# A change to a kernel

A Trainium2 kernel in raw Bass. Each change is traced through the code before it is run; then its result is given, and at the end why.

## The inputs

From the reference program:

~~~python
kernel_name = 'mk_adaln_d1_jaxref_r4_df1b01'
~~~

The reference program's inputs, by name, type and shape:

~~~text
L0_attn_x: float32 [4, 2048, 512]
L0_attn_Wqkv: float32 [1536, 512]
L0_attn_bqkv: float32 [1536]
L0_attn_Wo: float32 [512, 512]
L0_attn_bo: float32 [512]
L0_ffn_gate_weight: float32 [128, 512]
L0_ffn_gate_up_proj: float32 [48, 384, 512]
L0_ffn_down_proj: float32 [48, 512, 192]
L0_ffn_old_to_new: int32 [128]
L0_c: float32 [4, 512]
L0_wmod: float32 [512, 3072]
~~~

## The kernel

This version passes the check below. Parts that the changes do not touch are left out, as marked.

~~~python
from contextlib import ExitStack
import numpy as np
import concourse.bass as bass
from concourse import mybir
F32 = mybir.dt.float32
F32R = mybir.dt.float32r
BF16 = mybir.dt.bfloat16
I32 = mybir.dt.int32
ALU = mybir.AluOpType
ACT = mybir.ActivationFunctionType
AX = mybir.AxisListType
P = 128
NB, T, C, H, HD = 4, 2048, 512, 16, 32
KT = C // P
CH = 512
NCH = T // CH
TPC = CH // P
NT = T // P
GH = P // HD
NG = H // GH
NTOK = NB * T
NOLD, NEW, TOPK = 128, 48, 8
# ... lines 23 to 27 left out
SCALE = float(HD) ** -0.5
# ... lines 29 to 32 left out
K_ID, K_NEG, K_U, K_ONE = 0, 128, 640, 768
K_I48, K_A16, K_B16, K_P1, K_BD, K_DUM, K_T4 = 896, 944, 960, 976, 977, 985, 1001
K_MH = 1005
K_MT = 1009
NK = 1265
ONE = 1
def constants():
    k = np.zeros((P, NK), np.float32)
    p = np.arange(P)
# ... lines 42 to 45 left out
    k[:, K_I48:K_I48 + NEW] = np.arange(NEW)
# ... lines 47 to 51 left out
    k[:, K_T4:K_T4 + TPC] = np.arange(TPC)
    k[:, K_MT:K_MT + P] = NEG
    k[:, K_MT + P:K_MT + 2 * P] = np.where(p[:, None] > p[None, :], NEG, 0.0)
    k[:, K_MH:K_MH + TPC] = -0.5
    return k
def rope_tables():
    d = np.arange(HD // 2, dtype=np.float32)
    theta = np.power(np.float32(10000.0), (-np.power(np.float32(2.0), d) / np.float32(HD)).astype(np.float32)).astype(np.float32)
    pos = np.arange(1, T + 1, dtype=np.float32)
# ... lines 61 to 63 left out
    return (np.tile(np.concatenate([cos, cos]), (GH, 1)),
            np.tile(np.concatenate([-sin, sin]), (GH, 1)))
def plan():
    tiles = [(qb, c, min(CH, (qb + 1) * P - c * CH)) for qb in range(NT) for c in range(qb // TPC + 1)]
    units = []
    for j in range(NCH):
        units += [(j, kb, 0, False) for kb in range(0, TPC * j, 2)]
        units += [(j, TPC * j, 0, True), (j, TPC * j + 2, 2 * P, True)]
# ... lines 72 to 100 stand in the diff
    def begin(self, n):
        self.base, self.k = n * self.per, 0
    def link(self, ins, passed=None):
# ... lines 104 to 106 left out
        if passed is not None:
            self.eng.sem_inc(passed, 1)
    def end(self):
        assert self.k == self.per, self.k
def adaln_block(nc, x, wqkv, bqk, bv, wo, bo, cT, wmod, gwT, o2n_col, o2n_row, wgu, wdn, cos, sin, kst, out):
    with ExitStack() as ctx:
        sems = []
        def sem(name, bumped=True):
            s = ctx.enter_context(nc.semaphore(name))
            if bumped:
                sems.append(s)
            return s
# ... lines 119 to 122 left out
        otd = dram("otd", [NB, NG, P, T])
        table = dram("table", [NROW, ROW])
        idxd = dram("idxd", [2, NEW * 256], I32)
        at = [0]
        def place(name, shape, dt):
            size = int(np.prod(shape[1:])) * (2 if dt == BF16 else 4)
            t = nc.alloc_sbuf_tensor_at(name, shape, dt, offset=BASE + at[0])
            at[0] += (size + 63) // 64 * 64
            return t
        BASE = (nc.sbuf_base + 63) // 64 * 64
        K = place("consts", [P, NK], F32)
        hT = place("hT", [P, KT, T], F32)
# ... lines 135 to 156 left out
        at[0] = PHASE
        cs = place("cs", [P, 2, T], F32)
        W = place("W", [P, KT, 3 * P], F32)
        bqg = place("bqg", [P, 2], F32)
        bvg = place("bvg", [P, P], F32)
# ... lines 162 to 175 stand in the diff
        at[0] = PHASE
# ... lines 177 to 181 left out
        at[0] = PHASE
# ... lines 183 to 210 left out
        at[0] = PHASE
# ... lines 212 to 226 left out
        PS = ctx.enter_context(nc.psum_tensor("PS", [P, 8, 512], F32))
        S1 = [PS[:, 0], PS[:, 1]]
        S2 = [PS[:, 2:4], PS[:, 4:6]]
        O = [PS[:, 6], PS[:, 7]]
# ... lines 231 to 252 left out
        varC_ready = sem("varC_ready")
# ... lines 254 to 263 stand in the diff
        q_hi = sem("q_hi")
        q_lo = sem("q_lo")
        qk_in = [sem("qk_in0"), sem("qk_in1")]
# ... lines 267 to 272 stand in the diff
        pv_done = sem("pv_done")
        o_rec = sem("o_rec")
        o_norm = sem("o_norm")
        den_inv = sem("den_inv")
        ot_ready = sem("ot_ready")
        ot_out = sem("ot_out")
# ... lines 279 to 316 left out
        d_ps = sem("d_ps")
        wv_ready = sem("wv_ready")
        z_ready = sem("z_ready")
        scat = sem("scat", False)
        ENGINES = 5
        LOADED = 6 * 16
        def wait_apart(eng, sem, value):
            eng.wait_ge(sem, value if sem in (scat, *xg_in) else ONE + value)
            eng.sem_inc(passed, 1)
        def meet(eng, n):
            eng.sem_inc(passed, 1)
# ... lines 328 to 331 left out
        def _(sp):
            for s in sems:
                sp.sem_inc(s, ONE)
# ... lines 335 to 345 left out
            with sp.Fori(0, NB) as b:
                meet(sp, 3 * b + 1)
                with sp.Fori(0, NCH // 2) as jj:
                    for u in range(2):
                        wait_apart(sp, xhat_ready, TPC * (NCH * b + 2 * jj))
                        sp.dma_start(xin[:, u], x[b, 2 * jj + u].rearrange("(t p) c -> p t c", p=P)).then_inc(x_in[u], 16)
# ... lines 352 to 380 stand in the diff
                for i, m in ((0, GA), (2, CB1), (3, SB)):
                    sp.dma_start(rows[:, i], modd[b, m * C:(m + 1) * C].partition_broadcast(P)).then_inc(rows_in, 16)
                with sp.Fori(0, NCH) as j:
# ... lines 384 to 386 left out
                    for g in range(NG):
                        sp.dma_start(otc[:, g], otd[b, g, :, bass.ds(j * CH, CH)]).then_inc(c_in, 16)
                    sp.dma_start(xc[:, :, :], x[b, j].rearrange("(t p) c -> p t c", p=P)).then_inc(c_in, 16)
                    wait_apart(sp, x1_ready, ci + 1)
                    sp.dma_start(out[bass.ds(ci * CH, CH), :].rearrange("(t p) c -> p t c", p=P), x1[:, :, :]).then_inc(c_out, 16)
                    wait_apart(sp, h2_ready, ci + 1)
                    sp.dma_start(table[bass.ds(ci * CH, CH), 0:C].rearrange("(t p) c -> p t c", p=P), h2[:, :, :]).then_inc(c_out, 16)
                    wait_apart(sp, n_sb, ci + 1)
                    sp.dma_start(table[bass.ds(ci * CH, CH), C:ROW].rearrange("(t p) c -> p t c", p=P), gN[:, :, :]).then_inc(g_out, 16)
# ... lines 396 to 398 left out
            wait_apart(sp, slots_sb, 1)
# ... lines 400 to 420 stand in the diff
            nc.gpsimd.memset(tot[:, :], 0.0)
            nc.gpsimd.memset(Racc[:, :, :], 0.0)
            with pool.Fori(0, NB) as b:
                meet(pool, 3 * b + 1)
                with pool.Fori(0, NCH) as j:
                    wait_apart(pool, var_ready, NCH * b + j + 1)
                    nc.gpsimd.tensor_tensor(rsA[:, :], rsA[:, :], K[:, K_MH:K_MH + TPC], ALU.pow).then_inc(rs_done, 1)
                meet(pool, 3 * b + 2)
                nc.gpsimd.memset(QK[3 * HD:3 * HD + 1, :, 1, :].bitcast(F32), 1.0).then_inc(ones_set, 1)
# ... lines 430 to 450 stand in the diff
                wait_apart(pool, gabo, b + 1)
                with pool.Fori(0, NCH) as j:
                    ci = NCH * b + j
                    pool.wait_ge(c_in, ONE + 80 * (ci + 1))
                    nc.gpsimd.tensor_tensor(xc[:, :, :], xc[:, :, :], rows[:, 1:2].broadcast_to([P, TPC, C]), ALU.add).then_inc(xg_ready, 1)
# ... lines 456 to 465 stand in the diff
                    pool.indirect_dma_start(GBr[:, u, f, :], None, gbd[:, :],
                                            bass.IndirectOffsetOnAxis(ap=it[:, u, 1, f:f + 1], axis=0)).then_inc(xg_in[u], 16)
            def scatter(ee, u, first=False):
                for f in range(2):
                    wait_apart(pool, z_ready, 4 * ee + 2 * u + f + 1)
                    if not (first and f == 0):
# ... lines 472 to 488 stand in the diff
        @block.scalar
        def _(act):
            act.wait_ge(consts_in, ONE + 96)
            nc.scalar.activation(ce[:, :, :], csT[:, :, :], ACT.Exp, scale=-1.0).then_inc(silu_e, 1)
            with act.Fori(0, NB) as b:
                meet(act, 3 * b + 1)
                with act.Fori(0, NCH) as j:
                    ci = NCH * b + j
                    act.wait_ge(hT_ps, ONE + ci + 1)
                    for ct in range(KT):
# ... lines 499 to 528 stand in the diff
                    for t in range(TPC):
                        act.wait_ge(t_ps, ONE + TPC * ci + t + 1)
                        nc.scalar.activation(h2T[:, :, t * P:(t + 1) * P], PS[:, 2].rearrange("p (c q) -> p c q", c=KT), ACT.Copy).then_inc(t_sb, 1)
# ... lines 532 to 534 left out
                    nc.scalar.activation(gT[:, :, :], PS[:, 2].rearrange("p (c q) -> p c q", c=TPC), ACT.Copy).then_inc(gt_sb, 1)
                    act.wait_ge(gt_ps, ONE + 2 * ci + 2)
                    nc.scalar.activation(mTb[:, :, :], PS[:, 2].rearrange("p (c q) -> p c q", c=TPC), ACT.Copy).then_inc(gt_sb, 1)
            meet(act, 3 * NB + 1)
            def xt_copy(n):
                for i in range(2):
                    act.wait_ge(xt_ps, ONE + 2 * n + i + 1)
                    act.wait_ge(gu_ps, ONE + 2 * n)
                    nc.scalar.activation(XT[:, i], PS[:, i, 0:2 * CAP].rearrange("p (k s) -> p k s", k=2), ACT.Copy).then_inc(xt_sb, 1)
# ... lines 544 to 553 left out
        def _(pe):
            mm = nc.tensor.matmul
            pe.wait_ge(cs_ready, ONE + 1)
            for m in range(6):
                for k in range(KT):
                    last = mm(PS[0:NB, m], csT[:, k, :], wm[:, k, m * C:(m + 1) * C], start=k == 0, stop=k == KT - 1)
                last.then_inc(mod_ps, 1)
            pe.wait_ge(mod_done, ONE + 1)
            for i in range(2 * KT):
# ... lines 563 to 569 stand in the diff
                    ci = NCH * b + j
                    pe.wait_ge(hT_sb, ONE + KT * ci)
                    for t in range(TPC):
                        pe.wait_ge(xhat_ready, ONE + TPC * ci + t + 1)
                        for ct in range(KT):
                            last = nc.tensor.transpose(PS[:, ct, t * P:(t + 1) * P], xhat[:, t, ct * P:(ct + 1) * P], ident)
# ... lines 576 to 612 stand in the diff
                            u = step[2]
                            j, kb, q0, diag = UNITS[u]
                            n = NU * h + u
                            if u == 0:
# ... lines 617 to 639 stand in the diff
                    ci = NCH * b + j
                    pe.wait_ge(c_in, ONE + 80 * (ci + 1))
                    for t in range(TPC):
                        pe.wait_ge(y_used, ONE + TPC * ci + max(t - 1, 0))
                        for k in range(KT):
                            last = mm(PS[:, t % 2], otc[:, k, t * P:(t + 1) * P], wot[:, k, :], start=k == 0, stop=k == KT - 1)
# ... lines 646 to 710 left out
            def down(n, u, ee):
                pe.wait_ge(h_ready, ONE + n + 1)
                for f in range(2):
                    pe.wait_ge(z_ready, ONE + 2 * n)
                    for q in range(2):
                        last = mm(PS[0:HALF, 4 + f, :], hb[:, q, f * HALF:(f + 1) * HALF], Wd[:, u, q, :], start=q == 0, stop=q == 1)
                    last.then_inc(d_ps, 1)
# ... lines 718 to 732 left out
        def _(dve):
# ... lines 734 to 740 left out
            v.tensor_tensor(csT[:, :, :], csT[:, :, :], ce[:, :, :], ALU.mult).then_inc(cs_ready, 1)
# ... lines 742 to 751 left out
            for m in range(6):
# ... lines 753 to 756 left out
                elif m in (GA, GB):
# ... lines 758 to 761 left out
                    if m == GB:
                        v.tensor_tensor(dst, dst, sgn[:, :], ALU.mult).then_inc(mod_done, 1)
                    else:
                        pre.link(v.tensor_tensor(dst, dst, sgn[:, :], ALU.mult))
# ... lines 766 to 768 left out
            pre.link(v.tensor_copy(modc[:, :, :].rearrange("p b k -> p k b"), PS[:, 6, 0:2 * KT * NB].rearrange("p (k b) -> p k b", b=NB)))
# ... lines 770 to 776 stand in the diff
                    for u in range(2):
# ... lines 778 to 786 left out
                        v.tensor_scalar(rsA[:, :], mvA[:, :, 1], EPS, None, ALU.add).then_inc(var_ready, 1)
                        dve.wait_ge(rs_done, ONE + ci + 1)
                        dve.wait_ge(hT_ps, ONE + ci)
                        for t in range(TPC):
                            last = v.tensor_scalar(xhat[:, t, :], xin[:, u, t, :], mvA[:, t, 0:1], rsA[:, t:t + 1], ALU.subtract, ALU.mult)
                            last.then_inc(xhat_ready, 1)
# ... lines 793 to 822 stand in the diff
                                                       accum_out=part[:, qb, cc:cc + 1]).then_inc(s1_free, 1)
                            else:
# ... lines 825 to 835 stand in the diff
                            nn = NCH * h + j
# ... lines 837 to 848 stand in the diff
                    ci = NCH * b + j
                    c.begin(ci)
                    dve.wait_ge(c_out, ONE + 32 * ci)
                    for t in range(TPC):
                        dve.wait_ge(y_ps, ONE + TPC * ci + t + 1)
                        v.tensor_tensor(x1[:, t, :], PS[:, t % 2], rows[:, 0], ALU.mult).then_inc(y_used, 1)
                    dve.wait_ge(y_used, ONE + TPC * (ci + 1))
                    dve.wait_ge(xg_ready, ONE + ci + 1)
                    v.tensor_tensor(x1[:, :, :], x1[:, :, :], xc[:, :, :], ALU.add).then_inc(x1_ready, 1)
# ... lines 858 to 864 left out
                    v.tensor_scalar(rsC[:, :], mvC[:, :, 1], EPS, None, ALU.add).then_inc(varC_ready, 1)
# ... lines 866 to 876 left out
                    v.tensor_tensor(key[:, :, :], key[:, :, :], lmx[:, :].unsqueeze(2).broadcast_to([P, TPC, NOLD]), ALU.subtract).then_inc(key_ready, 1)
# ... lines 878 to 890 left out
                    v.tensor_tensor(ex[:, :, :], ex[:, :, :], gs[:, :].unsqueeze(2).broadcast_to([P, TPC, NOLD]), ALU.mult).then_inc(g_ready, 1)
# ... lines 892 to 919 left out
                    v.tensor_tensor(Racc[:, :, :].rearrange("p (b g) c -> p b (g c)", g=2), Racc[:, :, :].rearrange("p (b g) c -> p b (g c)", g=2),
                                    PS[:, 5:8], ALU.add).then_inc(r_sb, 1)
# ... lines 922 to 933 left out
            d.link(v.tensor_tensor(emp[:, :, :], emp[:, :, :], K[:, K_DUM:K_DUM + 16].unsqueeze(1).broadcast_to([P, 6, 16]), ALU.mult))
            d.link(v.tensor_tensor(tok1[:, :, :], tok1[:, :, :], emp[:, :, :], ALU.add))
            d.link(v.tensor_scalar(sidx[:, 0], tok1[:, :, :], 1.0, None, ALU.subtract))
            d.link(v.tensor_scalar(sidx[:, 1], sidx[:, 0], 11, None, ALU.logical_shift_right))
# ... lines 938 to 944 stand in the diff
                    g2 = PS[0:HALF, 2, 0:2 * CAP].rearrange("p (k s) -> p k s", k=2)
                    u2 = PS[0:HALF, 3, 0:2 * CAP].rearrange("p (k s) -> p k s", k=2)
                    dve.wait_ge(e_ready, ONE + e + 1)
                    ch.link(v.tensor_scalar(e1[:, :, :], e1[:, :, :], 1.0, None, ALU.add))
                    ch.link(v.reciprocal(e1[:, :, :], e1[:, :, :]))
                    ch.link(v.tensor_tensor(e1[:, :, :], e1[:, :, :], g2, ALU.mult))
                    dve.wait_ge(gu_ps, ONE + 2 * e + 2)
                    dve.wait_ge(d_ps, ONE + 2 * e)
                    v.tensor_tensor(hb[:, :, :], e1[:, :, :], u2, ALU.mult).then_inc(h_ready, 1)
# ... lines 954 to 968 stand in the diff
    def rows_first(w, n):
        return w.reshape(-1, P, n).transpose(1, 0, 2)
    w3 = np.asarray(L0_attn_Wqkv).reshape(3, NG, P, KT, P)
    b3 = np.asarray(L0_attn_bqkv).reshape(3, NG, P)
# ... lines 973 to 1002 left out
~~~

## The check

Each version is built for the chip and then run in the instruction-level simulator with its race detector on. The run must end, and the outputs must be finite and agree with the reference within bounds. A version can fail by a data race, a semaphore race, a deadlock, NaN or inf, wrong values, a read of memory that it has not written, or a refusal by the build. The simulator fills memory that was never written with NaN and refuses most reads of bytes that still belong to an earlier tile.

## Change 1, to the kernel above

~~~diff
--- before.py
+++ after.py
@@ -72,29 +72,44 @@
     return tiles, units
 TILES, UNITS = plan()
 NTILE, NU = len(TILES), len(UNITS)
-NS1 = GH * (NTILE + 1)
 NS2 = GH * NU
-PER_UNIT = 3
-def schedule():
-    out = [("max", 0, i) for i in range(NTILE)] + [("row", 0)]
-    late = []
+NPROJ = 3 * NCH
+FIRST_USES = NPROJ + NTILE + 1
+GROUP_USES = NPROJ + GH * (NTILE + 1)
+BATCH_USES = FIRST_USES + (NG - 1) * GROUP_USES + (GH - 1) * (NTILE + 1)
+LOADED_AT = 3
+def opening():
+    out = []
+    for j in range(NCH):
+        out += [("proj", 2 * j), ("proj", 2 * j + 1), ("rope", j), ("vproj", j), ("sum", j), ("split", j)]
+    return out + [("max", 0, i) for i in range(NTILE)] + [("row", 0)]
+def attention(more):
+    out, values = [], []
     for h in range(GH):
-        left = [("max", h + 1, i) for i in range(NTILE)] + [("row", h + 1)] if h + 1 < GH else []
+        beside = [[] for _ in range(NU)]
+        if more and h == 2:
+            for j in range(NCH):
+                beside[4 * j + 1].append(("proj", 2 * j))
+                beside[4 * j + 2] += [("proj", 2 * j + 1), ("rope", j)]
+                beside[4 * j + 4].append(("sum", j))
+                beside[min(4 * j + 5, NU - 1)].append(("split", j))
+        if more or h + 1 < GH:
+            for i in range(NTILE):
+                beside[LOADED_AT + i * (NU - LOADED_AT) // NTILE].append(("max", h + 1, i))
+            beside[NU - 1].append(("row", h + 1))
         for u in range(NU):
             out.append(("score", h, u))
-            out += left[:PER_UNIT]
-            left = left[PER_UNIT:]
-            out += late
-            late = []
-            if u:
-                out.append(("value", h, u - 1))
-                if UNITS[u][0] != UNITS[u - 1][0]:
-                    late.append(("norm", h, UNITS[u - 1][0]))
-            elif h:
-                out.append(("value", h - 1, NU - 1))
-                late.append(("norm", h - 1, NCH - 1))
-        assert not left
-    return out + late + [("value", GH - 1, NU - 1), ("norm", GH - 1, NCH - 1)]
+            fill = beside[u]
+            half = (len(fill) + 1) // 2
+            out += fill[:half] + values[:1] + fill[half:] + values[1:]
+            values = [("value", h, u, 0), ("value", h, u, 1)]
+            if u == NU - 1 or UNITS[u + 1][0] != UNITS[u][0]:
+                values.append(("norm", h, UNITS[u][0]))
+    if more:
+        out += [("vproj", 0)] + values + [("vproj", j) for j in range(1, NCH)]
+    else:
+        out += values
+    return out
 class Chain:
     def __init__(self, eng, sem, per):
         self.eng, self.sem, self.per = eng, sem, per
@@ -162,14 +177,12 @@
         part = place("part", [P, NT, NCH], F32)
         mx = place("mx", [P, NT], F32)
         mT = place("mT", [NT, P], F32R)
-        QK = place("QK", [P, GH, 2, T], F32R)
-        st = place("st", [P, 2, 4, CH], F32R)
+        QK = place("QK", [P, 2, 2, T], F32R)
+        st = place("st", [P, 4, T], F32R)
         V = place("V", [P, NT, GH, 2 * HD], F32)
         den = place("den", [P, T], F32)
         ot = place("ot", [P, T], F32)
-        at_pr = at[0]
         Pr = place("Pr", [P, 4, 2, CH], F32)
-        at[0] = at_pr
         qraw = place("qraw", [P, 2, CH], F32)
         qs = place("qs", [P, 2, CH], F32)
         t1 = place("t1", [P, 2, CH], F32)
@@ -254,10 +267,6 @@
         rsC_done = sem("rsC_done")
         w_in = sem("w_in")
         ones_set = sem("ones_set")
-        qk_ps = sem("qk_ps")
-        v_ps = sem("v_ps")
-        v_sb = sem("v_sb")
-        q_raw = sem("q_raw")
         q_shuf = sem("q_shuf")
         rope_mul = sem("rope_mul")
         rope_add = sem("rope_add")
@@ -267,6 +276,7 @@
         s1_ready = sem("s1_ready")
         s1_free = sem("s1_free")
         max_all = sem("max_all")
+        mt_ready = sem("mt_ready")
         mrow_in = sem("mrow_in")
         s2_ready = sem("s2_ready")
         exp_done = sem("exp_done")
@@ -352,29 +362,43 @@
                 meet(sp, 3 * b + 2)
                 sp.dma_start(cs[:, 0], cos).then_inc(w_in, 16)
                 sp.dma_start(cs[:, 1], sin).then_inc(w_in, 16)
-                with sp.Fori(0, NG) as g:
-                    gi = 4 * b + g
-                    wait_apart(sp, v_ps, NCH * gi)
-                    wait_apart(sp, v_sb, NCH * gi)
-                    wait_apart(sp, q_raw, 2 * NCH * gi)
+                def weights(g):
                     sp.dma_start(W[:, :, :], wqkv[g]).then_inc(w_in, 16)
                     sp.dma_start(bqg[:, :], bqk[g]).then_inc(w_in, 16)
                     sp.dma_start(bvg[:, :], bv[g].partition_broadcast(P)).then_inc(w_in, 16)
+                def stacks(gi, h):
+                    own = slice(h % GH * HD, (h % GH + 1) * HD)
+                    for blk, pair in enumerate((st[own, 0::2], st[own, 1:3], st[own, 0::3])):
+                        sp.dma_start(QK[blk * HD:(blk + 1) * HD, h % 2].bitcast(F32), pair.bitcast(F32)).then_inc(qk_in[h % 2], 16)
+                def max_row(gi, h):
+                    wait_apart(sp, mt_ready, GH * gi + h + 1)
+                    sp.dma_start(QK[3 * HD:3 * HD + 1, h % 2, 0, :].bitcast(F32), mT[:, :].bitcast(F32)).then_inc(mrow_in, 16)
+                def group(b, g, more):
+                    gi = NG * b + g
+                    wait_apart(sp, s2_ready, NS2 * gi)
+                    stacks(gi, 1)
+                    if more:
+                        wait_apart(sp, s1_free, BATCH_USES * b + GROUP_USES * g + FIRST_USES)
+                        weights(g + 1)
+                    max_row(gi, 1)
+                    for h in range(2, GH + more):
+                        wait_apart(sp, s2_ready, NS2 * gi + NU * (h - 1))
+                        if h == GH:
+                            wait_apart(sp, q_lo, NCH * (gi + 2))
+                        stacks(gi, h)
+                        max_row(gi, h)
                     for j in range(NCH):
-                        wait_apart(sp, q_lo, NCH * gi + j + 1)
-                        wait_apart(sp, pv_done, NS2 * gi)
+                        wait_apart(sp, ot_ready, NCH * gi + j + 1)
                         cols = slice(j * CH, (j + 1) * CH)
-                        s = st[:, j % 2]
-                        for h in range(GH):
-                            own = slice(h * HD, (h + 1) * HD)
-                            for blk, pair in enumerate((s[own, 0::2], s[own, 1:3], s[own, 0::3])):
-                                sp.dma_start(QK[blk * HD:(blk + 1) * HD, h, :, cols].bitcast(F32), pair.bitcast(F32)).then_inc(qk_in[j % 2], 16)
-                    for h in range(GH):
-                        wait_apart(sp, s1_free, NS1 * gi + (NTILE + 1) * (h + 1))
-                        sp.dma_start(QK[3 * HD:3 * HD + 1, h, 0, :].bitcast(F32), mT[:, :].bitcast(F32)).then_inc(mrow_in, 16)
-                    wait_apart(sp, ot_ready, gi + 1)
-                    sp.dma_start(otd[b, g], ot[:, :]).then_inc(ot_out, 16)
-                wait_apart(sp, ot_out, 64 * (b + 1))
+                        sp.dma_start(otd[b, g, :, cols], ot[:, cols]).then_inc(ot_out, 16)
+                weights(0)
+                wait_apart(sp, q_lo, NCH * (NG * b + 1))
+                stacks(NG * b, 0)
+                max_row(NG * b, 0)
+                with sp.Fori(0, NG - 1) as g:
+                    group(b, g, True)
+                group(b, NG - 1, False)
+                wait_apart(sp, ot_out, 16 * NCH * NG * (b + 1))
                 meet(sp, 3 * b + 3)
                 sp.dma_start(wot[:, :, :], wo).then_inc(rows_in, 16)
                 sp.dma_start(rows[:, 4], bo.partition_broadcast(P)).then_inc(rows_in, 16)
@@ -400,21 +424,21 @@
             for i in range(2):
                 sp.dma_start(idxd[i].rearrange("(g p b) -> p g b", g=6, p=P), sidx[:, i]).then_inc(slots_out, 16)
             wait_apart(sp, slots_out, 32)
-            def fetch(ee, u, first=False):
-                if not first:
-                    wait_apart(sp, scat, 64 * ee - 32 + 32 * u)
-                    wait_apart(sp, d_ps, 4 * ee - 2 + 2 * u)
+            def fetch(ee, u, before=None):
+                if before is not None:
+                    wait_apart(sp, scat, 64 * before + 32 + 32 * u)
+                    wait_apart(sp, d_ps, 4 * before + 2 + 2 * u)
                 for i in range(2):
                     sp.dma_start(it[:, u, i, :],
                                  idxd[i, bass.ds(ee * 512 + u * 256, CAP)].rearrange("(f p) -> p f", p=HALF),
                                  allow_slow_non_contiguous=True).then_inc(it_in[u], 16)
                 sp.dma_start(Wg[:, u], wgu[2 * ee + u]).then_inc(we_in[u], 16)
                 sp.dma_start(Wd[:, u], wdn[2 * ee + u]).then_inc(we_in[u], 16)
-            fetch(0, 0, first=True)
-            fetch(0, 1, first=True)
-            with sp.Fori(1, NEW // 2) as ee:
-                fetch(ee, 0)
-                fetch(ee, 1)
+            fetch(0, 0)
+            fetch(0, 1)
+            with sp.Fori(0, NEW // 2 - 1) as before:
+                fetch(before + 1, 0, before)
+                fetch(before + 1, 1, before)
         @block.gpsimd
         def _(pool):
             nc.gpsimd.memset(zrow[:, :], 0.0).then_inc(zero_ready, 1)
@@ -430,21 +454,25 @@
                 wait_apart(pool, ones_set, 3 * b + 1)
                 nc.gpsimd.memset(part[:, :, :], -3e38).then_inc(ones_set, 1)
                 nc.gpsimd.memset(V[:, :, :, HD:2 * HD], 1.0).then_inc(ones_set, 1)
-                with pool.Fori(0, NG) as g:
-                    gi = 4 * b + g
-                    for j in range(NCH):
-                        ck = NCH * gi + j
-                        cols = slice(j * CH, (j + 1) * CH)
-                        if j == 0:
-                            pool.wait_ge(w_in, ONE + 32 * (b + 1) + 48 * (gi + 1))
-                        pool.wait_ge(q_raw, ONE + 2 * ck + 2)
-                        pool.wait_ge(q_lo, ONE + ck)
-                        nc.gpsimd.tensor_tensor(t1[:, :, :], qraw[:, :, :], cs[:, 0:1, cols].broadcast_to([P, 2, CH]), ALU.mult).then_inc(rope_mul, 1)
-                        pool.wait_ge(q_shuf, ONE + ck + 1)
-                        nc.gpsimd.tensor_tensor(qs[:, :, :], qs[:, :, :], cs[:, 1:2, cols].broadcast_to([P, 2, CH]), ALU.mult).then_inc(rope_mul, 1)
-                    wait_apart(pool, o_rec, NCH * GH * (gi + 1))
-                    pool.wait_ge(den_inv, ONE + gi + 1)
-                    nc.gpsimd.tensor_tensor(ot[:, :], ot[:, :], den[:, :], ALU.mult).then_inc(ot_ready, 1)
+                def run(gi, steps, rotated):
+                    for step in steps:
+                        if step[0] == "rope":
+                            j = step[1]
+                            ck = NCH * gi + NCH * rotated + j
+                            cols = slice(j * CH, (j + 1) * CH)
+                            pool.wait_ge(q_shuf, ONE + ck + 1)
+                            pool.wait_ge(q_lo, ONE + ck)
+                            nc.gpsimd.tensor_tensor(t1[:, :, :], qraw[:, :, :], cs[:, 0:1, cols].broadcast_to([P, 2, CH]), ALU.mult).then_inc(rope_mul, 1)
+                            nc.gpsimd.tensor_tensor(qs[:, :, :], qs[:, :, :], cs[:, 1:2, cols].broadcast_to([P, 2, CH]), ALU.mult).then_inc(rope_mul, 1)
+                        elif step[0] == "norm" and step[1] == GH - 1:
+                            j = step[2]
+                            cols = slice(j * CH, (j + 1) * CH)
+                            pool.wait_ge(den_inv, ONE + NCH * gi + j + 1)
+                            nc.gpsimd.tensor_tensor(ot[:, cols], ot[:, cols], den[:, cols], ALU.mult).then_inc(ot_ready, 1)
+                run(NG * b, opening(), 0)
+                with pool.Fori(0, NG - 1) as g:
+                    run(NG * b + g, attention(True), 1)
+                run(NG * b + NG - 1, attention(False), 1)
                 meet(pool, 3 * b + 3)
                 pool.wait_ge(rows_in, ONE + 80 * (b + 1))
                 nc.gpsimd.tensor_tensor(rows[:, 1], rows[:, 0], rows[:, 4], ALU.mult).then_inc(gabo, 1)
@@ -456,10 +484,10 @@
                     wait_apart(pool, varC_ready, ci + 1)
                     nc.gpsimd.tensor_tensor(rsC[:, :], rsC[:, :], K[:, K_MH:K_MH + TPC], ALU.pow).then_inc(rsC_done, 1)
             meet(pool, 3 * NB + 1)
-            def gather(ee, u, first=False):
+            def gather(ee, u, before=None):
                 wait_apart(pool, it_in[u], 32 * (ee + 1))
-                if not first:
-                    wait_apart(pool, z_ready, 4 * ee - 2 + 2 * u)
+                if before is not None:
+                    wait_apart(pool, z_ready, 4 * before + 2 + 2 * u)
                 for f in range(2):
                     pool.indirect_dma_start(X[:, u, f, :], None, table[:, :],
                                             bass.IndirectOffsetOnAxis(ap=it[:, u, 0, f:f + 1], axis=0)).then_inc(xg_in[u], 16)
@@ -472,17 +500,18 @@
                         wait_apart(pool, scat, 64 * ee + 32 * u + 16 * f)
                     pool.indirect_dma_start(out[:, :], bass.IndirectOffsetOnAxis(ap=it[:, u, 0, f:f + 1], axis=0),
                                             z[:, u, f, :], None, compute_op=ALU.add).then_inc(scat, 16)
-            gather(0, 0, first=True)
-            gather(0, 1, first=True)
+            gather(0, 0)
+            gather(0, 1)
             scatter(0, 0, first=True)
-            gather(1, 0)
+            gather(1, 0, 0)
             scatter(0, 1)
-            with pool.Fori(1, NEW // 2 - 1) as ee:
-                gather(ee, 1)
+            with pool.Fori(0, NEW // 2 - 2) as before:
+                ee = before + 1
+                gather(ee, 1, before)
                 scatter(ee, 0)
-                gather(ee + 1, 0)
+                gather(ee + 1, 0, ee)
                 scatter(ee, 1)
-            gather(NEW // 2 - 1, 1)
+            gather(NEW // 2 - 1, 1, NEW // 2 - 2)
             scatter(NEW // 2 - 1, 0)
             scatter(NEW // 2 - 1, 1)
             pool.wait_ge(scat, 32 * NEW)
@@ -499,30 +528,27 @@
                         nc.scalar.activation(hT[:, ct, bass.ds(j * CH, CH)], PS[:, ct], ACT.Identity,
                                              bias=modc[:, b, ct:ct + 1], scale=modc[:, b, KT + ct:KT + ct + 1]).then_inc(hT_sb, 1)
                 meet(act, 3 * b + 2)
-                with act.Fori(0, NG) as g:
-                    gi = 4 * b + g
-                    act.wait_ge(w_in, ONE + 32 * (b + 1) + 48 * (gi + 1))
-                    act.wait_ge(pv_done, ONE + NS2 * gi)
-                    for j in range(NCH):
-                        ck = NCH * gi + j
-                        for i in range(2):
-                            act.wait_ge(qk_ps, ONE + 2 * ck + i + 1)
-                            act.wait_ge(rope_add, ONE + ck)
-                            nc.scalar.activation(qraw[:, i], S2[j % 2][:, i], ACT.Identity, bias=bqg[:, i:i + 1]).then_inc(q_raw, 1)
-                        act.wait_ge(rope_add, ONE + ck + 1)
-                        if j >= 2:
-                            act.wait_ge(qk_in[j % 2], ONE + 384 * gi + 192)
-                        else:
-                            act.wait_ge(qk_in[j % 2], ONE + 384 * gi)
-                        nc.scalar.activation(st[:, j % 2, 0::2], t1[:, :, :], ACT.Copy).then_inc(q_hi, 1)
-                    act.wait_ge(q_lo, ONE + NCH * (gi + 1))
-                    for h in range(GH):
-                        for u, (j, kb, q0, diag) in enumerate(UNITS):
+                def run(gi, steps, split):
+                    for step in steps:
+                        if step[0] == "split":
+                            j = step[1]
+                            cols = slice(j * CH, (j + 1) * CH)
+                            act.wait_ge(rope_add, ONE + NCH * gi + NCH * split + j + 1)
+                            if j == 0:
+                                for i in range(2):
+                                    act.wait_ge(qk_in[i], ONE + 96 * gi + 96 * split)
+                            nc.scalar.activation(st[:, 0::2, cols], t1[:, :, :], ACT.Copy).then_inc(q_hi, 1)
+                        elif step[0] == "score":
+                            h, u = step[1:]
+                            j, kb, q0, diag = UNITS[u]
                             n = NU * h + u
                             act.wait_ge(s2_ready, ONE + NS2 * gi + n + 1)
-                            if n >= 4:
-                                act.wait_ge(pv_done, ONE + NS2 * gi + n - 3)
+                            act.wait_ge(pv_done, ONE + NS2 * gi + max(n - 3, 0))
                             nc.scalar.activation(Pr[:, n % 4, :, q0:CH], S2[n % 2][:, :, q0:CH], ACT.Exp, scale=SCALE).then_inc(exp_done, 1)
+                run(NG * b, opening(), 0)
+                with act.Fori(0, NG - 1) as g:
+                    run(NG * b + g, attention(True), 1)
+                run(NG * b + NG - 1, attention(False), 1)
                 meet(act, 3 * b + 3)
                 with act.Fori(0, NCH) as j:
                     ci = NCH * b + j
@@ -563,7 +589,6 @@
                 m, ct = (SA, i) if i < KT else (CA1, i - KT)
                 last = nc.tensor.transpose(PS[:, 6, i * NB:(i + 1) * NB], mods[:, m * C + ct * P:m * C + (ct + 1) * P], K[0:NB, K_ID:K_ID + NB])
             last.then_inc(modT_ps, 1)
-            order = schedule()
             with pe.Fori(0, NB) as b:
                 meet(pe, 3 * b + 1)
                 with pe.Fori(0, NCH) as j:
@@ -576,37 +601,37 @@
                     last.then_inc(hT_ps, 1)
                 meet(pe, 3 * b + 2)
                 wait_apart(pe, ones_set, 3 * (b + 1))
-                with pe.Fori(0, NG) as g:
-                    gi = 4 * b + g
-                    pe.wait_ge(w_in, ONE + 32 * (b + 1) + 48 * (gi + 1))
-                    for j in range(NCH):
-                        cols = slice(j * CH, (j + 1) * CH)
-                        pe.wait_ge(q_raw, ONE + 2 * (NCH * gi + max(j - 1, 0)))
-                        for i in range(2):
+                def run(b, gi, s1, first, steps, ahead):
+                    n1 = first
+                    for step in steps:
+                        kind, h = step[:2]
+                        if kind in ("proj", "vproj", "max", "row"):
+                            if kind == "proj" and h == 0:
+                                pe.wait_ge(w_in, ONE + 32 * (b + 1) + 48 * (gi + 1 + ahead))
+                            if kind == "max" and step[2] == 0:
+                                pe.wait_ge(qk_in[h % 2], ONE + 96 * gi + 48 * (h // 2 + 1))
+                            if kind == "row":
+                                pe.wait_ge(max_all, ONE + GH * gi + h + 1)
+                            pe.wait_ge(s1_free, ONE + s1 + max(n1 - 1, 0))
+                        if kind == "proj":
+                            j, i = h // 2, h % 2
                             for k in range(KT):
-                                last = mm(S2[j % 2][:, i], W[:, k, i * P:(i + 1) * P], hT[:, k, cols], start=k == 0, stop=k == KT - 1)
-                            last.then_inc(qk_ps, 1)
-                        pe.wait_ge(v_sb, ONE + NCH * gi + max(j - 1, 0))
-                        for t in range(TPC):
-                            for k in range(KT):
-                                last = mm(S1[j % 2][:, t * P:(t + 1) * P], hT[:, k, j * CH + t * P:j * CH + (t + 1) * P],
-                                          W[:, k, 2 * P:3 * P], start=k == 0, stop=k == KT - 1)
-                        last.then_inc(v_ps, 1)
-                    pe.wait_ge(v_sb, ONE + NCH * (gi + 1))
-                    for i in range(2):
-                        pe.wait_ge(qk_in[i], ONE + 384 * (gi + 1))
-                    n1 = 0
-                    for step in order:
-                        kind, h = step[:2]
-                        if kind == "max":
+                                last = mm(S1[n1 % 2], W[:, k, i * P:(i + 1) * P], hT[:, k, j * CH:(j + 1) * CH], start=k == 0, stop=k == KT - 1)
+                            last.then_inc(s1_ready, 1)
+                            n1 += 1
+                        elif kind == "vproj":
+                            for t in range(TPC):
+                                for k in range(KT):
+                                    last = mm(S1[n1 % 2][:, t * P:(t + 1) * P], hT[:, k, h * CH + t * P:h * CH + (t + 1) * P],
+                                              W[:, k, 2 * P:3 * P], start=k == 0, stop=k == KT - 1)
+                            last.then_inc(s1_ready, 1)
+                            n1 += 1
+                        elif kind == "max":
                             qb, c, w = TILES[step[2]]
-                            pe.wait_ge(s1_free, ONE + NS1 * gi + max(n1 - 1, 0))
-                            mm(S1[n1 % 2][:, 0:w], QK[0:3 * HD, h, 0, qb * P:(qb + 1) * P], QK[0:3 * HD, h, 1, c * CH:c * CH + w],
+                            mm(S1[n1 % 2][:, 0:w], QK[0:3 * HD, h % 2, 0, qb * P:(qb + 1) * P], QK[0:3 * HD, h % 2, 1, c * CH:c * CH + w],
                                start=True, stop=True).then_inc(s1_ready, 1)
                             n1 += 1
                         elif kind == "row":
-                            pe.wait_ge(max_all, ONE + GH * gi + h + 1)
-                            pe.wait_ge(s1_free, ONE + NS1 * gi + max(n1 - 1, 0))
                             nc.tensor.transpose(S1[n1 % 2][0:NT, 0:P], mx[:, :], ident).then_inc(s1_ready, 1)
                             n1 += 1
                         elif kind == "score":
@@ -617,23 +642,30 @@
                                 pe.wait_ge(mrow_in, ONE + 16 * (GH * gi + h + 1))
                             pe.wait_ge(exp_done, ONE + NS2 * gi + max(n - 1, 0))
                             for i in range(2):
-                                last = mm(S2[n % 2][:, i, q0:CH], QK[0:3 * HD + 1, h, 1, (kb + i) * P:(kb + i + 1) * P],
-                                          QK[0:3 * HD + 1, h, 0, j * CH + q0:(j + 1) * CH], start=True, stop=not diag)
+                                last = mm(S2[n % 2][:, i, q0:CH], QK[0:3 * HD + 1, h % 2, 1, (kb + i) * P:(kb + i + 1) * P],
+                                          QK[0:3 * HD + 1, h % 2, 0, j * CH + q0:(j + 1) * CH], start=True, stop=not diag)
                                 if diag:
                                     last = mm(S2[n % 2][:, i, q0:q0 + (i + 1) * P], idbf[:, :], mtbf[:, (1 - i) * P:2 * P], start=False, stop=True)
                             last.then_inc(s2_ready, 1)
                         elif kind == "value":
-                            u = step[2]
+                            u, i = step[2:]
                             j, kb, q0, diag = UNITS[u]
                             n = NU * h + u
-                            pe.wait_ge(exp_done, ONE + NS2 * gi + n + 1)
-                            if kb == 0:
-                                pe.wait_ge(o_norm, ONE + NCH * GH * gi + max(NCH * h + j - 1, 0))
-                            for i in range(2):
-                                r = max(kb + i - TPC * j, 0)
-                                last = mm(O[j % 2][0:2 * HD, r * P:CH], V[:, kb + i, h, :], Pr[:, n % 4, i, r * P:CH],
-                                          start=kb + i == 0, stop=kb + i == TPC * (j + 1) - 1)
-                            last.then_inc(pv_done, 1)
+                            if i == 0:
+                                pe.wait_ge(exp_done, ONE + NS2 * gi + n + 1)
+                                if n == 0:
+                                    pe.wait_ge(s1_free, ONE + s1 + first)
+                                if kb == 0:
+                                    pe.wait_ge(o_norm, ONE + NCH * GH * gi + max(NCH * h + j - 1, 0))
+                            r = max(kb + i - TPC * j, 0)
+                            last = mm(O[j % 2][0:2 * HD, r * P:CH], V[:, kb + i, h, :], Pr[:, n % 4, i, r * P:CH],
+                                      start=kb + i == 0, stop=kb + i == TPC * (j + 1) - 1)
+                            if i == 1:
+                                last.then_inc(pv_done, 1)
+                run(b, NG * b, BATCH_USES * b, 0, opening(), 0)
+                with pe.Fori(0, NG - 1) as g:
+                    run(b, NG * b + g, BATCH_USES * b + GROUP_USES * g, FIRST_USES, attention(True), 1)
+                run(b, NG * b + NG - 1, BATCH_USES * b, GROUP_USES * (NG - 1) + FIRST_USES, attention(False), 1)
                 meet(pe, 3 * b + 3)
                 wait_apart(pe, rows_in, 80 * (b + 1))
                 with pe.Fori(0, NCH) as j:
@@ -770,7 +802,6 @@
             pre.end()
             a = Chain(dve, chA, 2)
             c = Chain(dve, chC, 19)
-            order = schedule()
             with dve.Fori(0, NB) as b:
                 meet(dve, 3 * b + 1)
                 with dve.Fori(0, NCH // 2) as jj:
@@ -793,30 +824,40 @@
                         a.end()
                 meet(dve, 3 * b + 2)
                 wait_apart(dve, ones_set, 3 * (b + 1))
-                with dve.Fori(0, NG) as g:
-                    gi = 4 * b + g
-                    dve.wait_ge(w_in, ONE + 32 * (b + 1) + 48 * (gi + 1))
-                    for j in range(NCH):
-                        ck = NCH * gi + j
-                        swap = list(range(HD // 2, HD)) + list(range(HD // 2))
-                        wait_apart(dve, q_raw, 2 * ck + 2)
-                        v.stream_shuffle(qs[:, :, :], qraw[:, :, :], swap).then_inc(q_shuf, 1)
-                        dve.wait_ge(v_ps, ONE + ck + 1)
-                        v.tensor_tensor(V[:, TPC * j:TPC * (j + 1), :, 0:HD],
-                                        S1[j % 2].rearrange("p (t h d) -> p t h d", t=TPC, h=GH),
-                                        bvg[:, :].rearrange("p (h d) -> p h d", h=GH).unsqueeze(1).broadcast_to([P, TPC, GH, HD]),
-                                        ALU.add).then_inc(v_sb, 1)
-                        dve.wait_ge(rope_mul, ONE + 2 * ck + 2)
-                        v.tensor_tensor(t1[:, :, :], t1[:, :, :], qs[:, :, :], ALU.add).then_inc(rope_add, 1)
-                        dve.wait_ge(q_hi, ONE + ck + 1)
-                        dve.wait_ge(rope_add, ONE + ck + 1)
-                        v.tensor_tensor(st[:, j % 2, 1::2], t1[:, :, :], st[:, j % 2, 0::2], ALU.subtract).then_inc(q_lo, 1)
-                    n1 = 0
-                    for step in order:
+                swap = list(range(HD // 2, HD)) + list(range(HD // 2))
+                def run(gi, s1, first, steps, ahead):
+                    n1 = first
+                    for step in steps:
                         kind, h = step[:2]
-                        if kind == "max":
+                        if kind == "proj":
+                            dve.wait_ge(s1_ready, ONE + s1 + n1 + 1)
+                            v.tensor_scalar(qraw[:, h % 2], S1[n1 % 2], bqg[:, h % 2:h % 2 + 1], None, ALU.add).then_inc(s1_free, 1)
+                            n1 += 1
+                        elif kind == "rope":
+                            wait_apart(dve, s1_free, s1 + n1)
+                            v.stream_shuffle(qs[:, :, :], qraw[:, :, :], swap).then_inc(q_shuf, 1)
+                        elif kind == "sum":
+                            ck = NCH * gi + NCH * ahead + h
+                            dve.wait_ge(rope_mul, ONE + 2 * ck + 2)
+                            v.tensor_tensor(t1[:, :, :], t1[:, :, :], qs[:, :, :], ALU.add).then_inc(rope_add, 1)
+                        elif kind == "split":
+                            ck = NCH * gi + NCH * ahead + h
+                            cols = slice(h * CH, (h + 1) * CH)
+                            dve.wait_ge(q_hi, ONE + ck + 1)
+                            dve.wait_ge(rope_add, ONE + ck + 1)
+                            v.tensor_tensor(st[:, 1::2, cols], t1[:, :, :], st[:, 0::2, cols], ALU.subtract).then_inc(q_lo, 1)
+                        elif kind == "vproj":
+                            dve.wait_ge(s1_ready, ONE + s1 + n1 + 1)
+                            if h == 0:
+                                dve.wait_ge(pv_done, ONE + NS2 * gi + NS2 * ahead)
+                            v.tensor_tensor(V[:, TPC * h:TPC * (h + 1), :, 0:HD],
+                                            S1[n1 % 2].rearrange("p (t h d) -> p t h d", t=TPC, h=GH),
+                                            bvg[:, :].rearrange("p (h d) -> p h d", h=GH).unsqueeze(1).broadcast_to([P, TPC, GH, HD]),
+                                            ALU.add).then_inc(s1_free, 1)
+                            n1 += 1
+                        elif kind == "max":
                             qb, cc, w = TILES[step[2]]
-                            wait_apart(dve, s1_ready, NS1 * gi + n1 + 1)
+                            wait_apart(dve, s1_ready, s1 + n1 + 1)
                             if cc == qb // TPC:
                                 v.tensor_tensor_reduce(out=S1[n1 % 2][:, 0:w], in0=S1[n1 % 2][:, 0:w], in1=K[:, K_NEG + CH - w:K_NEG + CH],
                                                        scale=1.0, scalar=-3e38, op0=ALU.add, op1=ALU.max,
@@ -825,11 +866,13 @@
                                 v.reduce_max(part[:, qb, cc:cc + 1], S1[n1 % 2][:, 0:w], AX.X).then_inc(s1_free, 1)
                             n1 += 1
                         elif kind == "row":
-                            dve.wait_ge(s1_free, ONE + NS1 * gi + n1)
+                            dve.wait_ge(s1_free, ONE + s1 + n1)
                             v.reduce_max(mx[:, :], part[:, :, :], AX.X).then_inc(max_all, 1)
                             dve.wait_ge(mrow_in, ONE + 16 * (GH * gi + h))
-                            dve.wait_ge(s1_ready, ONE + NS1 * gi + n1 + 1)
-                            v.tensor_scalar(mT[:, :], S1[n1 % 2][0:NT, 0:P], -1.0, None, ALU.mult).then_inc(s1_free, 1)
+                            dve.wait_ge(s1_ready, ONE + s1 + n1 + 1)
+                            v.tensor_scalar(mT[:, :], S1[n1 % 2][0:NT, 0:P], -1.0, None, ALU.mult).then_inc(mt_ready, 1)
+                            dve.wait_ge(mt_ready, ONE + GH * gi + h + 1)
+                            dve.sem_inc(s1_free, 1)
                             n1 += 1
                         elif kind == "norm":
                             j = step[2]
@@ -837,12 +880,17 @@
                             last_u = max(u for u in range(NU) if UNITS[u][0] == j)
                             dve.wait_ge(pv_done, ONE + NS2 * gi + NU * h + last_u + 1)
                             if nn == 0:
-                                dve.wait_ge(ot_out, ONE + 16 * gi)
+                                dve.wait_ge(ot_out, ONE + 16 * NCH * gi)
                             own, cols = slice(h * HD, (h + 1) * HD), slice(j * CH, (j + 1) * CH)
                             v.tensor_copy(ot[own, cols], O[j % 2][0:HD, :]).then_inc(o_rec, 1)
                             v.tensor_copy(den[own, cols], O[j % 2][HD:2 * HD, :]).then_inc(o_norm, 1)
-                    dve.wait_ge(o_norm, ONE + NCH * GH * (gi + 1))
-                    v.reciprocal(den[:, :], den[:, :]).then_inc(den_inv, 1)
+                            if h == GH - 1:
+                                dve.wait_ge(o_norm, ONE + NCH * GH * gi + nn + 1)
+                                v.reciprocal(den[:, cols], den[:, cols]).then_inc(den_inv, 1)
+                run(NG * b, BATCH_USES * b, 0, opening(), 0)
+                with dve.Fori(0, NG - 1) as g:
+                    run(NG * b + g, BATCH_USES * b + GROUP_USES * g, FIRST_USES, attention(True), 1)
+                run(NG * b + NG - 1, BATCH_USES * b, GROUP_USES * (NG - 1) + FIRST_USES, attention(False), 1)
                 meet(dve, 3 * b + 3)
                 wait_apart(dve, rows_in, 80 * (b + 1))
                 with dve.Fori(0, NCH) as j:
@@ -938,7 +986,7 @@
             dve.sem_inc(slots_sb, 1)
             d.end()
             ch = Chain(dve, chE, 3)
-            def expert(ee, first=False):
+            def expert(ee, before=None):
                 for u in range(2):
                     e = 2 * ee + u
                     ch.begin(e)
@@ -954,15 +1002,15 @@
                     dve.wait_ge(xg_in[u], 64 * (ee + 1))
                     v.tensor_copy(wv[:, u, :], X[:, u, :, bass.ds(C + 2 * ee + u, 1)].rearrange("p f o -> p (f o)")).then_inc(wv_ready, 1)
                     dve.wait_ge(wv_ready, ONE + e + 1)
-                    if not first:
-                        dve.wait_ge(scat, 64 * ee - 32 + 32 * u)
+                    if before is not None:
+                        dve.wait_ge(scat, 64 * before + 32 + 32 * u)
                     for f in range(2):
                         dve.wait_ge(d_ps, ONE + 2 * e + f + 1)
                         v.scalar_tensor_tensor(z[:, u, f, :], PS[0:HALF, 4 + f, :], wv[:, u, f:f + 1], GBr[:, u, f, :], ALU.mult, ALU.mult).then_inc(z_ready, 1)
                     ch.end()
-            expert(0, first=True)
-            with dve.Fori(1, NEW // 2) as ee:
-                expert(ee)
+            expert(0)
+            with dve.Fori(0, NEW // 2 - 1) as before:
+                expert(before + 1, before)
 _INS = ("x", "wqkv", "bqk", "bv", "wo", "bo", "cT", "wmod", "gwT", "o2n_col", "o2n_row", "wgu", "wdn", "cos", "sin", "kst")
 def laid_out(L0_attn_x, L0_attn_Wqkv, L0_attn_bqkv, L0_attn_Wo, L0_attn_bo, L0_ffn_gate_weight, L0_ffn_gate_up_proj,
              L0_ffn_down_proj, L0_ffn_old_to_new, L0_c, L0_wmod):
~~~

### Trace

1. Hunks in order.
- Host code: `schedule` becomes `opening` and `attention`, with new use counts.
- Layout: QK shrinks to two head slots, st holds all T columns, and Pr no longer overlays qraw/qs/t1.
- Semaphores: qk_ps, v_ps, v_sb and q_raw go; mt_ready arrives.
- SP: weights, stacks, max_row, and chunked ot stores.
- SP, Pool and DVE expert loops: re-based from `ee` to `before`.
- Pool, ACT, PE and DVE attention: `run` over step lists. The q/k projections move from S2 to the S1 banks 0-1, and the q/k bias moves from ACT to DVE.

2. Counts. NTILE is 4(1+2+3+4)=40, NU is 2+4+6+8=20, NS2=80, NPROJ=12. FIRST_USES=12+41=53, and the opening has 8 proj, 4 vproj, 40 max and 1 row. GROUP_USES=12+164=176, and `attention(True)` holds heads 1..4 of max/row plus 12 projections. BATCH_USES=53+528+123=704, which matches 53, three groups of 176, and 123 for the last. 176 and 704 are even, so `n1 % 2` keeps its parity from `first`=53; the last group starts at 581, also odd, after an odd true count. The PE and DVE banks agree.

3. Step lists. The max slot is 3+i*17//40: i=0 gives 3 and i=39 gives 19, inside NU. The row is appended after it at 19. For j=3 the entries are proj at 13 and 14, rope 14, sum 16, split 17. For j=0 split sits at 5 ahead of proj 2, since iteration 0 appends first. Every list index exists.

4. Space. QK+st+Pr were 65536+16384+16384=98304 bytes with the rotary buffers overlaid. They are now 32768+32768+16384 plus 3x4096=94208. Growth is negative.

5. S1 banks. PE waits `s1_free, ONE + s1 + max(n1 - 1, 0)`. Use n1 needs use n1-2 freed, which is count n1-1. Each proj, vproj and max increments s1_free once. Does row? Its mT write now increments mt_ready, then `dve.wait_ge(mt_ready, ...)` and `dve.sem_inc(s1_free, 1)`. A sequencer increment alone is not a completion signal, but the wait on mt_ready in front makes it one. Row also waited for s1_free at s1+n1, so no earlier increment is outstanding. The count stays whole.

6. QK slots. `stacks(gi,1)` overwrites slot 1 after s2_ready 80*gi, when the previous group's head 3 scores are complete. Heads 2, 3 and 4 wait for 80gi+20, +40 and +60, the last scores of heads 0, 1 and 2. The same waits free row 96 for max_row. Max steps for a head precede its scores on PE, and the Trainium skill's TensorE page states that matmuls complete in program order. PE waits qk_in[h%2] for 96gi+48(h//2+1): h=0 gives 48, h=2 gives 96, h=4 gives 144 over 96gi. Each stack posts 3x16=48, so each wait needs every DMA issued so far on that slot, and a later stack cannot be issued before the scores in between. Nothing meets a wait early.

7. Is st overwritten while stacks still read it? ACT's first split waits for both qk_in at 96gi+96, meaning heads 0,2 and 1,3 have landed. Later j follow in order, and DVE's low halves follow q_hi. Head 4 reads the new st only after q_lo NCH*(gi+2). At gi=0 that is 8: 4 from the opening and 4 from this group. For batch 1 the opening waits 96*4=384 on each slot. Batch 0 posts slot 0 as 1+2+2+2+1=8 stacks, or 384, and slot 1 as 8. These agree. The slices `0::2`, `1:3` and `0::3` select hi/hi, q-lo/k-hi and q-hi/k-lo, all [32,2,T].

8. Rotary chain. DVE proj writes qraw; rope waits s1_free at s1+n1, then shuffles. Pool waits q_shuf ck+1 and q_lo ck, so t1 is released by both readers. DVE sum waits rope_mul 2ck+2, and the next proj into qraw comes after that sum in both lists. qs is rewritten at rope j+1, after split j waited rope_add ck+1. cs has no direct wait on Pool now; PE's w_in wait at proj 0, then s1_ready, then q_shuf carries it. The same path covers bqg and bvg on DVE.

9. Weights. w_in for the opening is 32(b+1)+48(4b+1), and inside a group 48(gi+2). `weights(g+1)` waits s1_free 704b+176g+53, which includes the trailing vproj 1..3, so W, bqg and bvg have no reader left.

10. V. The tail is vproj 0, value(3,19,0), value(3,19,1), norm, vproj 1..3. DVE's vproj 0 waits pv_done 80(gi+1), posted by a PE value that comes after PE's vproj 0. Does PE stall before it? value n=79 has kb=14 and waits only exp_done. vproj 0 at n1=225 needs 224 freed, uses up to the last max. vproj 2 needs vproj 0 freed, which then happens. No cycle. The next group's first value waits s1_free at s1+first, so V is complete.

11. Scores and Pr. Score n waits exp_done n-1 for S2[n%2]. ACT waits pv_done n-3 for Pr[n%4], with pv_done posted at i==1 so both halves have been read. 80 is a multiple of 4, and n<4 waits for the whole previous group. O[j%2] waits o_norm nn-1. These hold at n=0, 40 and 79.

12. Cross-engine deadlock in head 2: ACT split 0 (after score 5) waits for DVE sum, Pool rope and PE proj. PE up to there needs exps at most through score 4, which ACT issues before the split. SP must already have issued stacks 3; it waits on 80gi+40 and on row 2, both from head 1. DVE row h waits mrow_in for h rows, which SP sent before. SP's ot stores wait on norms of the finished group only, while the next norm 0 waits ot_out 64*gi. All these edges point backwards in the list.

13. The removed `wait_apart(pool, o_rec, ...)`: is ot ordered before Pool's multiply? Pool waits den_inv 4gi+j+1. The reciprocal waits `o_norm, ONE + NCH * GH * gi + nn + 1`, and the ot copy precedes that o_norm copy in DVE's queue, a strict FIFO on the PSUM page, with the next op starting after the pipe drains. Completion of the o_norm copy therefore stands behind the ot copy. Heads 0..2 of those columns are older still. Closed, with slightly less margin than the explicit wait.

14. Row data. mT is rewritten after mrow_in covers h earlier rows; max_row waits mt_ready GH*gi+h+1; score waits mrow_in one higher. For h=4 the index rolls onto the next group's row 0.

15. Expert loops: with ee=before+1, 64ee-32 is 64before+32, 4ee-2 is 4before+2. Pool's loop gives ee 1..22, then 23. Unchanged meaning.

16. Operands: DVE tensor_scalar reads PSUM with an SBUF [P,1] scalar, which is legal; Pool touches only SBUF. The meet internals and Chain are left out of the print. The removed semaphore names have no surviving printed use.

17. No fault was found. The riskiest new access is Pool's read of ot without the o_rec wait, closed by the o_norm wait ahead of the reciprocal that posts den_inv. Next is the reuse of st, closed by `act.wait_ge(qk_in[i], ONE + 96 * gi + 96 * split)`. The forecast is that it passes.

Verdict before the run: it passes the check (chance of passing: 82 in 100).

### Result

The version passed the check.

## Why change 1 passed

A near version failed with a data race:

~~~text
RaceCondition: Single-core race (core 0)
WRITE(qraw_85) without proper synchronization with prior op READ(qraw_85) which is Pool instruction #19, but this WRITE is only synchronized with Pool instructions through #18.
Prior Instruction I-853 :  PL TensorTensor wait:S[q_lo]>=R[Pool_tmp_850] out=[dt.float32@t1_87_set:[[1024, 128], [1, 1024]]] in=[dt.float32@qraw_85_set:[[1024, 128], [1, 1024]], dt.float32@cs_72_set:[[4096, 128], [0, 2], [1, 512]]] op=AluOpType.mult  update:S[rope_mul]++1
[cut]
~~~

From that version to this one (the hunks that bear on the fault; 7 others are left out):

~~~diff
--- before.py
+++ after.py
@@ -84,8 +82,5 @@
     out = []
     for j in range(NCH):
-        out += [("proj", 2 * j), ("proj", 2 * j + 1), ("rope", j)]
-        if j:
-            out += [("sum", j - 1), ("split", j - 1)]
-    out += [("vproj", 0), ("sum", NCH - 1), ("split", NCH - 1)] + [("vproj", j) for j in range(1, NCH)]
+        out += [("proj", 2 * j), ("proj", 2 * j + 1), ("rope", j), ("vproj", j), ("sum", j), ("split", j)]
     return out + [("max", 0, i) for i in range(NTILE)] + [("row", 0)]
 def attention(more):
~~~

The easiest place to break is the single `qraw` buffer. DVE's "proj" step writes `qraw[:, h % 2]` after waiting only on `s1_ready`, which carries nothing from Pool about the current block. The only edge that frees `qraw` is DVE's "sum" step, `dve.wait_ge(rope_mul, ONE + 2 * ck + 2)`: it covers both Pool multiplies, the first of which reads `qraw`. So "sum" j must come before ("proj", 2j+2) in DVE's list.

The passing `opening()` gives that order: `("rope", j), ("vproj", j), ("sum", j), ("split", j)` and only then the next block. `attention` does too: sum 0 sits in `beside[4]`, proj 2 in `beside[5]`, and each later j adds 4 to both.

The near version's `opening()` put `("sum", j - 1)` after `("rope", j)`, so proj 2 and 3 came before sum 0. Its message names the Pool read I-853, the multiply of `qraw` into `t1`, and a WRITE of `qraw` ordered with Pool only through #18. The writer is cut from the message; the printed code writes `qraw` only in DVE's `tensor_scalar` of a "proj" step, and the printed hunk reorders only `opening()`. The rule comes from the code and the message: a write to a reused buffer needs a wait that covers its last reader on another engine.

The trace in hindsight. The forecast was right. Step 8 decided it: "the next proj into qraw comes after that sum in both lists" is exactly the order that the near version lacked. Recounted, it holds: sum j at 4j+4, proj 2j+2 at 4j+5 in `attention`, and list order in `opening`. Step 17 named Pool's read of `ot` as the riskiest access; the near run points to `qraw` instead, which step 8 had closed in one clause. The pass settles for the simulator the doubts over slot reuse in `QK` and `st`, the head 2 cycle, and the dropped `o_rec` wait of step 13; it settles none of them for the chip. Step 16 left the `meet` internals and Chain open as unprinted.

To carry over. When steps of a pipeline over one unduplicated buffer are reordered, find for each rewrite the wait that covers the last reader on the other engine, and check in every step list that the wait still comes before the rewrite.
